# A change to a kernel

A Trainium2 kernel in Tile for eight cores. Each change is traced through the code before it is run; then its result is given, and at the end why.

## The inputs

From the reference program:

~~~python
kernel_name = 'mk_xattn_ffn_d1_seqx_r2_340537'
~~~

The reference program's inputs, by name, type and shape, before any split over the cores:

~~~text
x: bfloat16 [8, 512, 2048]
ctx_4096: bfloat16 [8, 512, 2048]
L0_ffn_W: bfloat16 [2048, 2048]
L0_ffn_bias: bfloat16 [2048]
L0_ffn_A: bfloat16 [16, 16, 2048]
L0_ffn_Bf: bfloat16 [16, 2048, 16]
L0_ffn_coeffs: bfloat16 [16]
L0_ffn_scales: bfloat16 [16]
~~~

## The kernel

This version passes the check below.

~~~python
import numpy as np
import concourse.bass as bass
import concourse.tile as tile
from concourse import mybir
from concourse.libnrt import (
    PhysicalAddress,
    get_dma_mask_from_physical,
    logical_to_physical_core_id,
)
BF = mybir.dt.bfloat16
FH = mybir.dt.float16
F32 = mybir.dt.float32
OP = mybir.AluOpType
ACT = mybir.ActivationFunctionType
ENG = mybir.EngineType
GROUPS = [list(range(8))]
P = 128
CORES = ("core_a", "core_b", "hbm")
def input_shard_spec():
    return {
        "x": (CORES, None, None),
        "ctx_4096": (CORES, None, None),
        "L0_ffn_W": (CORES, None),
        "L0_ffn_Bf": (None, CORES, None),
    }
def _bases():
    s = 1 / np.sqrt(512.0)
    ks = np.concatenate([[256], np.arange(1, 256)])[None, :]
    cyc, odd = 2 * np.pi * ks / 512, 2 * np.pi * (2 * np.arange(256)[None, :] + 1) / 1024
    j = np.arange(256)[:, None]
    h = np.where(j == 0, 0.5, 1.0)
    FC, FS, NC, NS = (s * f(w * (j - 255.5)) for w in (cyc, odd) for f in (np.cos, np.sin))
    KC, KS, KN, KM = (s * f(w * j) * h for w in (cyc, odd) for f in (np.cos, np.sin))
    FC[:, 0] = 0
    KS[:, 0] = 0
    dc = np.zeros((256, 128))
    dc[:, 0] = h[:, 0] / 1024
    last = np.zeros((128, 128))
    last[0, 0] = 0.5
    wr = np.where(ks.T == 256, 1.0, 2.0)
    t = np.arange(256)[None, :] + 0.5
    IC, IS = wr * np.cos(cyc.T * t), -wr * np.sin(cyc.T * t)
    IC[0] = 0
    HC, HS = np.cos(odd.T * t), -np.sin(odd.T * t)
    fold = lambda m: m.reshape(2, 128, -1).transpose(1, 0, 2).reshape(128, -1)
    fwd = np.concatenate([fold(m) for m in (FC, FS, KC, KS, dc)] + [last] + [fold(m) for m in (KN, KM, NC, NS)], 1)
    inv = np.concatenate([fold(m) for m in (IC, IS, IC / 2, IS / 2, HC, HS)], 1)
    eye = np.eye(128)
    eyes = np.concatenate([eye, eye, eye, -eye], 1)
    return (a.astype(np.float16) for a in (fwd, inv, eyes))
def kernel(tc, ins, outs):
    nc = tc.nc
    x, ctx = ins["x"], ins["ctx_4096"]
    W, A, Bf = ins["L0_ffn_W"], ins["L0_ffn_A"], ins["L0_ffn_Bf"]
    out = outs[0]
    fwd_np, inv_np, eyes_np = _bases()
    fwd_d = nc.inline_tensor(fwd_np, name="fwd_basis")
    inv_d = nc.inline_tensor(inv_np, name="inv_basis")
    eyes_d = nc.inline_tensor(eyes_np, name="eyes")
    NFW = fwd_np.shape[1]
    flip_d = nc.dram_tensor("flip", [256, 2048], FH)
    land = nc.dram_tensor("land", [4, 2, 8, P, 1024], BF)
    from contextlib import ExitStack
    with ExitStack() as es:
        pool = lambda name, bufs=1, **k: es.enter_context(tc.sbuf_pool(name=name, bufs=bufs, **k))
        const = pool("const")
        keep = pool("keep")
        small = pool("small", 4)
        mid = pool("mid")
        dbl = pool("dbl", 2)
        tri = pool("tri", 3)
        ps = es.enter_context(tc.psum_pool(name="ps", bufs=2))
        xt = keep.tile([P, 4, 2048], BF, name="xt")
        x2 = xt[:].bitcast(FH)
        wall = keep.tile([P, 8, 16, 256], FH, name="wall")
        wmine = keep.tile([P, 16, 256], FH, name="wmine")
        fwd = const.tile([P, NFW], FH, name="fwd")
        inv = const.tile([P, 6, 2, 256], FH, name="inv")
        eyes = const.tile([P, 512], FH, name="eyes")
        vl = const.tile([P, 2048], BF, name="vl")
        eyeb = const.tile([P, P], BF, name="eyeb")
        bt = const.tile([P, 2, 256], FH, name="bt")
        eps = const.tile([P, 1], F32, name="eps")
        junk = const.tile([P, 1], F32, name="junk")
        avg = const.tile([P, P], FH, name="avg")
        mrow = const.tile([P, 256], FH, name="mrow")
        xi = const.tile([P, 2], mybir.dt.int32, name="xi")
        ki = const.tile([P, 2, 4], mybir.dt.int32, name="ki")
        ones = const.tile([1, P], FH, name="ones")
        yi = const.tile([P, 2], mybir.dt.int32, name="yi")
        mv1 = const.tile([P, 4, 2], F32, name="mv1")
        rs1 = const.tile([P, 4], F32, name="rs1")
        mr1 = const.tile([P, 4], F32, name="mr1")
        wa = wall[:, 0:2].rearrange("p a j o -> p (a j o)").bitcast(BF).rearrange("p (i d) -> p i d", i=4)
        jk = wall[:, 2, 0:8].rearrange("p j o -> p (j o)")
        tt, ts = nc.vector.tensor_tensor, nc.vector.tensor_scalar
        at = bass.IndirectOffsetOnAxis
        nc.vector.memset(eps[:], 1e-5)
        nc.vector.memset(avg[:], -1 / 2048.0)
        nc.vector.memset(ones[:], 1.0)
        nc.scalar.activation(junk[:], eps[:], ACT.Sqrt)
        nc.gpsimd.iota(xi[:], pattern=[[-P, 2]], base=511, channel_multiplier=-1)
        for j in range(2):
            nc.sync.dma_start(out=xt[:, j, :], in_=x[0, j * P : (j + 1) * P, :])
            nc.gpsimd.indirect_dma_start(out=xt[:, 2 + j, :], out_offset=None, in_=x[0], in_offset=at(ap=xi[:, j : j + 1], axis=0))
        nc.gpsimd.iota(ki[:], pattern=[[-P * 4, 2], [1, 4]], base=1020, channel_multiplier=-4)
        nc.gpsimd.iota(yi[:], pattern=[[-P, 2]], base=255, channel_multiplier=-1)
        kts = []
        def load_ctx(c):
            kt = dbl.tile([P, 4, 512], BF, name="kt")
            nc.sync.dma_start(out=kt[:, 0:2, :], in_=ctx[0, 255:511, c * 512 : (c + 1) * 512].rearrange("(j p) f -> p j f", p=P))
            for j in range(2):
                nc.gpsimd.indirect_dma_start(
                    out=kt[:, 2 + j, :],
                    out_offset=None,
                    in_=ctx[0].rearrange("r (c f) -> (r c) f", c=4),
                    in_offset=at(ap=ki[:, j, c : c + 1], axis=0),
                )
            kts.append(kt)
        nc.sync.dma_start(out=vl[:], in_=ctx[0, 511, :].partition_broadcast(P))
        load_ctx(0)
        nc.sync.dma_start(out=fwd[:, 0:2432], in_=fwd_d[:, 0:2432])
        nc.sync.dma_start(out=inv[:], in_=inv_d[:, :].rearrange("p (m t f) -> p m t f", m=6, t=2))
        load_ctx(1)
        nc.sync.dma_start(out=fwd[:, 2432:NFW], in_=fwd_d[:, 2432:NFW])
        nc.sync.dma_start(out=eyes[:], in_=eyes_d[:, :])
        bfl = small.tile([P, 2, 256], BF, name="bfl", bufs=1)
        cw = small.tile([P, 2, 2], BF, name="cw", bufs=1)
        wv = small.tile([P, 2], F32, name="wv", bufs=1)
        nc.sync.dma_start(out=wa[:, 0:2, :], in_=W[:, :].rearrange("(h p) d -> p h d", p=P))
        for h in range(2):
            nc.sync.dma_start(
                out=bfl[:, h, :].rearrange("p (e r) -> p e r", e=16),
                in_=Bf[:, h * P : (h + 1) * P, :].rearrange("e o r -> o e r"),
            )
            for i, nm in enumerate(("L0_ffn_coeffs", "L0_ffn_scales")):
                src = ins[nm][h * 8 : (h + 1) * 8].unsqueeze(1).unsqueeze(2).to_broadcast([8, 16, 1])
                nc.sync.dma_start(out=cw[:, h, i : i + 1], in_=src)
        nc.sync.dma_start(out=wa[:, 2:4, :], in_=A[:, :, :].rearrange("e r d -> (e r) d").rearrange("(h p) d -> p h d", p=P))
        FC, FS, KC, KS, KN, KM, NC, NS = range(8)
        fb = lambda m, t, f: fwd[:, m * 512 + (m >= 4) * 384 + t * 256 + f * P :][:, 0:P]
        IC, IS, GC, GS, HC, HS = range(6)
        vl2 = vl[:].bitcast(FH)
        def dft(dst, m, src, extra=()):
            pt = ps.tile([P, 2, 512], F32, name="dftps", tag="a")
            for f in range(2):
                mms = [(fb(m, t, f), src[:, t, :]) for t in range(2)] + (list(extra) if f == 0 else [])
                for i, (a, b) in enumerate(mms):
                    nc.tensor.matmul(pt[:, f, :], lhsT=a, rhs=b, start=(i == 0), stop=(i == len(mms) - 1))
            nc.scalar.copy(dst, pt[:])
        KF, K, QF, Q, S = ([None] * 4 for _ in range(5))
        def k_fold(c, eng):
            cs = slice(c * 512, (c + 1) * 512)
            kt = kts[c]
            nc.scalar.mul(vl2[:, cs], vl[:, cs], 2.0)
            ke, ko = mid.tile([P, 2, 512], FH, name="ke"), kt[:, 0:2, :].bitcast(FH)
            KF[c] = ke, ko
            eng.tensor_tensor(out=ke[:], in0=kt[:, 0:2, :], in1=kt[:, 2:4, :], op=OP.add)
            eng.tensor_tensor(out=ke[:], in0=ke[:], in1=vl2[:, cs].unsqueeze(1).to_broadcast([P, 2, 512]), op=OP.subtract)
            eng.tensor_tensor(out=ko, in0=kt[:, 0:2, :], in1=kt[:, 2:4, :], op=OP.subtract)
        def k_cyc(c):
            ke, ko = KF[c]
            K[c] = kc, ks = tri.tile([P, 4, 512], FH, name="kc"), tri.tile([P, 4, 512], FH, name="ks")
            dft(kc[:, 0:2], KC, ke)
            const_part = [(fwd[:, 2048 + t * P : 2176 + t * P], ke[:, t, :]) for t in range(2)]
            const_part.append((fwd[0:1, 2304:2432], vl2[0:1, c * 512 : (c + 1) * 512]))
            dft(ks[:, 0:2], KS, ko, const_part)
        def k_odd(c):
            (ke, ko), (kc, ks) = KF[c], K[c]
            dft(kc[:, 2:4], KN, ke)
            dft(ks[:, 2:4], KM, ko)
        def q_fold(c, eng, norm=None):
            cs = slice(c * 512, (c + 1) * 512)
            xn = mid.tile([P, 4, 512], FH, name="xn")
            qe = mid.tile([P, 2, 512], FH, name="qe")
            QF[c] = qe, xn[:, 0:2, :]
            for j in range(4):
                if norm is nc.scalar:
                    nc.scalar.activation(xn[:, j, :], xt[:, j, cs], ACT.Identity, bias=mr1[:, j : j + 1], scale=rs1[:, j : j + 1])
                else:
                    ts(out=xn[:, j, :], in0=xt[:, j, cs], scalar1=mv1[:, j, 0:1], scalar2=rs1[:, j : j + 1], op0=OP.subtract, op1=OP.mult)
            eng.tensor_tensor(out=qe[:], in0=xn[:, 0:2, :], in1=xn[:, 2:4, :], op=OP.add)
            eng.tensor_tensor(out=xn[:, 0:2, :], in0=xn[:, 0:2, :], in1=xn[:, 2:4, :], op=OP.subtract)
        def q_dft(c):
            qe, qo = QF[c]
            Q[c] = qc, qs = mid.tile([P, 2, 512], FH, name="qc"), mid.tile([P, 2, 512], FH, name="qs")
            dft(qc[:], FC, qe)
            dft(qs[:], FS, qo)
        def cross(c):
            (qc, qs), (kc, ks) = Q[c], K[c]
            S[c] = s = mid.tile([P, 2, 2, 512], FH, name="S")
            tt(out=s[:, 0], in0=qc[:], in1=kc[:, 0:2], op=OP.mult)
            tt(out=s[:, 1], in0=qc[:], in1=ks[:, 0:2], op=OP.mult)
            tt(out=qc[:], in0=qs[:], in1=ks[:, 0:2], op=OP.mult)
            tt(out=s[:, 0], in0=s[:, 0], in1=qc[:], op=OP.add)
            tt(out=qs[:], in0=qs[:], in1=kc[:, 0:2], op=OP.mult)
            tt(out=s[:, 1], in0=s[:, 1], in1=qs[:], op=OP.subtract)
        scs = {}
        def corr(c, ct):
            cp = ps.tile([P, 2, 256], F32, name="cp", tag="corr")
            for m in range(2):
                for f in range(2):
                    nc.tensor.matmul(cp[:, m, :], lhsT=S[c][:, m, f, ct * P : (ct + 1) * P], rhs=inv[:, IC + m, f, :], start=(f == 0), stop=(f == 1))
            eo = dbl.tile([P, 2, 256], F32, name="eo")
            nc.scalar.copy(eo[:], cp[:])
            sc = dbl.tile([P, 2, 257], F32, name="sc")
            scs[c, ct] = sc
            flat = sc[:].rearrange("p a b -> p (a b)")
            pool_tt = nc.gpsimd.tensor_tensor
            pool_tt(out=flat[:, 1:256], in0=eo[:, 0, 0:255], in1=eo[:, 1, 0:255], op=OP.add)
            pool_tt(out=flat[:, 257:512], in0=eo[:, 0, 1:256], in1=eo[:, 1, 1:256], op=OP.subtract)
            pool_tt(out=flat[:, 512:513], in0=eo[:, 0, 255:256], in1=eo[:, 1, 255:256], op=OP.add)
            pool_tt(out=flat[:, 0:1], in0=eo[:, 0, 0:1], in1=eo[:, 1, 0:1], op=OP.subtract)
        wns = {}
        def top(c, ct):
            sc = scs[c, ct]
            rest = mid.tile([P, 2, 256], F32, name="rest")
            cp = sc[:, :, 0:256]
            m8 = small.tile([P, 8], F32, name="m8")
            n8 = small.tile([P, 8], F32, name="n8")
            nm = small.tile([P, 2], F32, name="nm")
            ex = tri.tile([P, 2, 256], FH, name="ex")
            nc.vector.max(out=m8[:], in_=cp)
            ts(out=nm[:, 0:1], in0=m8[:, 0:1], scalar1=-1.0, scalar2=None, op0=OP.mult)
            nc.scalar.activation(ex[:], cp, ACT.Exp, bias=nm[:, 0:1], scale=1.0)
            nc.vector.match_replace(out=rest[:], in_to_replace=m8[:], in_values=cp, imm_value=-3.0e38)
            nc.vector.max(out=n8[:], in_=rest[:])
            nc.vector.scalar_tensor_tensor(out=ex[:], in0=cp, scalar=n8[:, 3:4], in1=ex[:], op0=OP.is_ge, op1=OP.mult, accum_out=nm[:, 1:2])
            nc.vector.reciprocal(nm[:, 1:2], nm[:, 1:2])
            wns[c, ct] = ex, nm
        def top_scale(c, ct):
            ex, nm = wns[c, ct]
            nc.scalar.mul(ex[:], ex[:], nm[:, 1:2])
        WF = [None] * 4
        def w_fold(c, ct):
            if ct == 0:
                WF[c] = mid.tile([P, 4, 512], FH, name="wf")
            wn = wns[c, ct][0]
            wp = ps.tile([P, 4, P], F32, name="wp", tag="corr")
            for t in range(2):
                o2 = wp[:, 2 * t : 2 * t + 2, :]
                for h in range(2):
                    nc.tensor.matmul(o2, lhsT=wn[:, h, t * P : (t + 1) * P], rhs=eyes[:, h * 256 : (h + 1) * 256], start=(h == 0), stop=(h == 1))
            nc.scalar.copy(WF[c][:, :, ct * P : (ct + 1) * P], wp[:])
        WS = [None] * 4
        def w_dft(c):
            wfr = WF[c][:].rearrange("p (t e) c -> p e t c", e=2)
            WS[c] = wc, ws = mid.tile([P, 4, 512], FH, name="wc"), mid.tile([P, 4, 512], FH, name="ws")
            dft(wc[:, 0:2], FC, wfr[:, 0])
            dft(ws[:, 0:2], FS, wfr[:, 1])
            dft(wc[:, 2:4], NC, wfr[:, 0])
            dft(ws[:, 2:4], NS, wfr[:, 1])
        PR = [None] * 4
        def conv_mul(c):
            (kc, ks), (wc, ws) = K[c], WS[c]
            pr = mid.tile([P, 4, 512], FH, name="pr")
            PR[c] = pr, kc
            for h in (slice(0, 2), slice(2, 4)):
                tt(out=pr[:, h], in0=kc[:, h], in1=wc[:, h], op=OP.mult)
                tt(out=kc[:, h], in0=kc[:, h], in1=ws[:, h], op=OP.mult)
                tt(out=wc[:, h], in0=ks[:, h], in1=wc[:, h], op=OP.mult)
                tt(out=ws[:, h], in0=ks[:, h], in1=ws[:, h], op=OP.mult)
                tt(out=kc[:, h], in0=kc[:, h], in1=wc[:, h], op=OP.subtract)
                tt(out=pr[:, h], in0=pr[:, h], in1=ws[:, h], op=OP.add)
        cvs, evs, uvs = {}, {}, {}
        def conv(c, i):
            t, o = divmod(i, 2)
            re, im = PR[c]
            cv = cvs[c, i] = ps.tile([P, 512], F32, name="cv", tag="conv")
            g, h = ((GC, re), (HS, im)) if o == 0 else ((HC, re), (GS, im))
            mms = [(inv[:, m, f, t * P : (t + 1) * P], src[:, f + (2 if m >= HC else 0), :]) for m, src in (g, h) for f in range(2)]
            if o == 0:
                mms.insert(0, (ones[:], K[c][1][0:1, 0, :]))
            for k, (a, b) in enumerate(mms):
                nc.tensor.matmul(cv[:], lhsT=a, rhs=b, start=(k == 0), stop=(k == len(mms) - 1))
        def conv_out(c, i, eng=None):
            t, o = divmod(i, 2)
            if o == 0:
                evs[c, t] = mid.tile([P, 2, 512], FH, name="ev")
            ev = evs[c, t]
            nc.scalar.copy(ev[:, o, :], cvs[c, i][:])
            if o == 1:
                eng = eng or nc.gpsimd
                uv = uvs[c, t] = mid.tile([P, 2, 512], FH, name="uv")
                eng.tensor_tensor(out=uv[:, 0, :], in0=ev[:, 0, :], in1=ev[:, 1, :], op=OP.add)
                eng.tensor_tensor(out=uv[:, 1, :], in0=ev[:, 0, :], in1=ev[:, 1, :], op=OP.subtract)
        def residual(c, t):
            both = slice(t, t + 3, 2)
            cs = slice(c * 512, (c + 1) * 512)
            tt(out=x2[:, both, cs], in0=uvs[c, t][:], in1=xt[:, both, cs], op=OP.add)
        def w_small():
            tt(out=wv[:], in0=cw[:, :, 0], in1=cw[:, :, 1], op=OP.mult)
            for g in range(2):
                pt = ps.tile([P, 2, P], BF, name="pt", tag="conv")
                for h in range(2):
                    nc.tensor.transpose(pt[:, h, :], bfl[:, h, g * P : (g + 1) * P], eyeb[:])
                ts(out=bt[:, g, :].rearrange("p (h q) -> p h q", h=2), in0=pt[:], scalar1=wv[:, g : g + 1], scalar2=None, op0=OP.mult)
        def w_eff(j):
            pw = ps.tile([P, 2, 256], F32, name="pw", tag="conv")
            for k in range(2):
                ds = slice((j + k) * P, (j + k + 1) * P)
                for g in range(2):
                    nc.tensor.matmul(pw[:, k, :], lhsT=wa[:, 2 + g, ds], rhs=bt[:, g, :], start=(g == 0), stop=False)
                for h in range(2):
                    nc.tensor.matmul(pw[:, k, h * P : (h + 1) * P], lhsT=wa[:, h, ds], rhs=eyes[:, 0:P], start=False, stop=(h == 1))
            nc.scalar.copy(wmine[:, j : j + 2, :], pw[:])
        def w_centre():
            pm = ps.tile([P, 256], F32, name="pm", tag="conv")
            for j in range(16):
                nc.tensor.matmul(pm[:], lhsT=avg[:], rhs=wmine[:, j, :], start=(j == 0), stop=(j == 15))
            nc.scalar.copy(mrow[:], pm[:])
            for j in range(0, 16, 4):
                nc.gpsimd.tensor_tensor(out=wmine[:, j : j + 4, :], in0=wmine[:, j : j + 4, :], in1=mrow[:].unsqueeze(1).to_broadcast([P, 4, 256]), op=OP.add)
        def w_gather():
            with tc.collective(replica_groups=GROUPS, shared_outs=[wall[:]], sems=1) as cc:
                inc = cc.remote_dma_broadcast_einops(
                    wall[:].rearrange("p r j o -> p r (j o)"),
                    wmine[:].rearrange("p j o -> p (j o)"),
                    remote_sem=cc.sems[0],
                    repeat="R p f -> S p R f",
                )
                cc.wait_inc(cc.sems[0], inc, acquire=[wall[:]])
        order = ExitStack()
        order.enter_context(tc.manual_schedule(engines={ENG.PE, ENG.Activation, ENG.DVE}))
        sm = small.tile([P, 2], F32, name="sm")
        nc.scalar.activation(jk, xt[:, 2, :], ACT.Square, accum_out=sm[:, 1:2])
        nc.scalar.activation(jk, xt[:, 2, :], ACT.Identity, accum_out=sm[:, 0:1])
        for j in (0, 1, 3):
            st = small.tile([P, 4, 6], F32, name="st")
            for c in range(4):
                nc.vector.bn_stats(out=st[:, c, :], in_=xt[:, j, c * 512 : (c + 1) * 512])
            nc.vector.bn_aggr(out=mv1[:, j, :], in_=st[:])
        k_fold(0, nc.vector)
        ts(out=sm[:], in0=sm[:], scalar1=1 / 2048.0, scalar2=None, op0=OP.mult)
        nc.vector.tensor_copy(mv1[:, 2, 0:1], sm[:, 0:1])
        tt(out=mv1[:, 2, 1:2], in0=sm[:, 0:1], in1=sm[:, 0:1], op=OP.mult)
        tt(out=mv1[:, 2, 1:2], in0=sm[:, 1:2], in1=mv1[:, 2, 1:2], op=OP.subtract)
        nc.scalar.activation(rs1[:], mv1[:, :, 1], ACT.Sqrt, bias=eps[:], scale=1.0)
        nc.scalar.activation(junk[:], rs1[:, 0:1], ACT.Exp, scale=0.0)
        nc.vector.reciprocal(rs1[:], rs1[:])
        nc.vector.scalar_tensor_tensor(out=mr1[:], in0=mv1[:, :, 0], scalar=-1.0, in1=rs1[:], op0=OP.mult, op1=OP.mult)
        q_fold(0, nc.vector)
        k_cyc(0)
        q_dft(0)
        k_odd(0)
        q_fold(1, nc.vector)
        k_fold(1, nc.vector)
        cross(0)
        k_cyc(1)
        nc.vector.tensor_copy(eyeb[:], eyes[:, 0:P])
        corr(0, 0)
        corr(0, 1)
        load_ctx(2)
        for c in range(4):
            for i in range(4):
                if c > 0 and i > 0:
                    conv_out(c - 1, i - 1)
                if i < 2:
                    corr(c, i + 2)
                if i == 1 and c < 2:
                    k_fold(c + 2, nc.gpsimd)
                    q_fold(c + 2, nc.vector, nc.scalar)
                top(c, i)
                if i > 0:
                    w_fold(c, i - 1)
                if c > 0:
                    conv(c - 1, i)
                elif i == 0:
                    k_odd(1)
                elif i == 1:
                    q_dft(1)
                    load_ctx(3)
                    w_small()
                else:
                    for j in range(4):
                        w_eff(8 * i - 16 + 2 * j)
                top_scale(c, i)
            if c > 0:
                conv_out(c - 1, 3)
                residual(c - 1, 0)
            w_fold(c, 3)
            if c == 3:
                nc.scalar.activation(junk[:], wns[3, 3][1][:, 1:2], ACT.Sqrt)
            w_dft(c)
            if c < 3:
                cross(c + 1)
            if c > 0:
                residual(c - 1, 1)
            conv_mul(c)
            if c == 0:
                w_centre()
                w_gather()
            if c < 2:
                k_cyc(c + 2)
            if c < 3:
                corr(c + 1, 0)
            if c < 2:
                k_odd(c + 2)
            if c < 3:
                corr(c + 1, 1)
            if c < 2:
                q_dft(c + 2)
        bias = vl
        nc.sync.dma_start(out=bias[:], in_=ins["L0_ffn_bias"][:].partition_broadcast(P))
        xT = lambda l: wmine[:, (l % 2) * 8 : (l % 2) * 8 + 8, :].rearrange("p a (b q) -> p (a b) q", b=2)
        def transp(l, j0, n):
            tp = ps.tile([P, n, P], FH, name="tp", tag="corr")
            for j in range(n):
                nc.tensor.transpose(tp[:, j, :], x2[:, l, (j0 + j) * P : (j0 + j + 1) * P], eyes[:, 0:P])
            nc.scalar.copy(xT(l)[:, j0 : j0 + n, :], tp[:])
        def ffn(fp, l, o0, js):
            for o in range(0, fp.shape[1]):
                for j in js:
                    nc.tensor.matmul(
                        fp[:, o, :].rearrange("p (r o) -> p r o", o=256),
                        lhsT=xT(l)[:, j, :],
                        rhs=wall[:, (o0 + o * 512) // 256 : (o0 + o * 512) // 256 + 2, j, :],
                        start=(j == 0),
                        stop=(j == 15),
                    )
        def rstd2(l):
            mv = small.tile([P, 4], F32, name="mv2")
            st = small.tile([P, 4, 6], F32, name="st")
            for c in range(4):
                nc.vector.bn_stats(out=st[:, c, :], in_=x2[:, l, c * 512 : (c + 1) * 512])
            nc.vector.bn_aggr(out=mv[:, 0:2], in_=st[:])
            nc.scalar.activation(mv[:, 3:4], mv[:, 1:2], ACT.Sqrt, bias=eps[:], scale=1.0)
            nc.vector.reciprocal(mv[:, 3:4], mv[:, 3:4])
            return mv
        def add_bias(l):
            nc.gpsimd.tensor_tensor(out=x2[:, l, :], in0=x2[:, l, :], in1=bias[:], op=OP.add)
        def finish_cols(cc, fp, mv, l, o0, n, sem):
            ob = mid.tile([P, 2048], BF, name="ob", tag=("wc", "ws")[o0 // 1024])
            os_ = slice(o0, o0 + n)
            nc.vector.scalar_tensor_tensor(out=ob[:, 0:n], in0=fp.rearrange("p a b -> p (a b)")[:, 0:n], scalar=mv[:, 3:4], in1=x2[:, l, os_], op0=OP.mult, op1=OP.add)
            ls = slice(l * P, (l + 1) * P)
            ld = land[l, o0 // 1024]
            for arm in tc.SwitchCoreId([ENG.Pool, ENG.SP], n=128):
                r = arm.logical % 8
                base = arm.logical - r
                phys = lambda q: logical_to_physical_core_id(base + q, arm.node_id_4, trn_type="TRN2")
                if r == 0:
                    if l == 0 and o0 == 0:
                        cc.wait_entry_barrier(synchronizes=[land[:]])
                    tot = sum(bin(get_dma_mask_from_physical(phys(q), arm.pa.phys)).count("1") for q in range(1, 8))
                    nc.sync.dma_start(out=out[0, ls, os_], in_=ob[:, 0:n])
                    cc.wait_inc(sem, tot, acquire=[ld])
                    for q in range(1, 8):
                        nc.sync.dma_start(out=out[q, ls, os_], in_=ld[q])
                else:
                    dp = PhysicalAddress.from_phys(phys(0), node_id=arm.node_id_4)
                    cc.remote_dma(
                        ld[r],
                        ob[:, 0:n],
                        remote_sem=sem,
                        pid=dp.pnc,
                        routing_id=dp.rid,
                        dma_engine_mask=get_dma_mask_from_physical(arm.pa.phys, dp.phys),
                    )
        with tc.collective(replica_groups=GROUPS, shared_outs=[land[:]], sems=8) as cc:
            fps = [ps.tile([P, 2, 512], F32, name="fp", tag="a") for _ in range(2)]
            transp(0, 0, 8)
            transp(0, 8, 4)
            ffn(fps[0], 0, 0, range(12))
            transp(1, 0, 8)
            transp(1, 8, 4)
            ffn(fps[1], 0, 1024, range(12))
            conv(3, 0)
            conv_out(3, 0)
            conv(3, 1)
            conv_out(3, 1, nc.vector)
            residual(3, 0)
            conv(3, 2)
            conv_out(3, 2)
            transp(0, 12, 4)
            conv(3, 3)
            conv_out(3, 3, nc.vector)
            residual(3, 1)
            mv = rstd2(0)
            add_bias(0)
            nc.sync.dma_start(out=flip_d[:, :].rearrange("(t p) d -> p t d", p=P), in_=x2[:, 2:4, :])
            for j in range(2):
                nc.gpsimd.indirect_dma_start(out=x2[:, 2 + j, :], out_offset=None, in_=flip_d[:, :], in_offset=at(ap=yi[:, j : j + 1], axis=0))
            ffn(fps[0], 0, 0, range(12, 16))
            transp(1, 12, 4)
            finish_cols(cc, fps[0][:], mv, 0, 0, 1024, cc.sems[0])
            ffn(fps[1], 0, 1024, range(12, 16))
            finish_cols(cc, fps[1][:], mv, 0, 1024, 1024, cc.sems[1])
            for l in range(1, 4):
                mv = rstd2(l)
                add_bias(l)
                for oh in range(2):
                    if oh == 1 and l < 3:
                        transp(l + 1, 0, 8)
                        transp(l + 1, 8, 8)
                    fp = ps.tile([P, 2, 512], F32, name="fp", tag="a")
                    ffn(fp, l, oh * 1024, range(16))
                    finish_cols(cc, fp[:], mv, l, oh * 1024, 1024, cc.sems[l * 2 + oh])
        order.close()
~~~

## The check

Each version is built for the chip and then run in the instruction-level simulator with its race detector on. The run must end, and the outputs must be finite and agree with the reference within bounds. A version can fail by a data race, a semaphore race, a deadlock, NaN or inf, wrong values, a read of memory that it has not written, or a refusal by the build. The simulator fills memory that was never written with NaN and refuses most reads of bytes that still belong to an earlier tile. Tile gives a tile its slot at its first write; tiles of one tag take their slots in the order in which the code first writes them, while other ready work may be reordered; a deadlock over slots is found when the kernel is built. The race detector takes semaphore waits and drains, with what follows from them, as order. Queue order serves between TensorE's matmuls and transposes, except in the row-tile case below; on another engine it does not order a compute instruction's write after an earlier compute instruction's read, whatever the distance. It also counts as data races, when nothing orders them, two engines on one PSUM bank and 32-partition quadrant, reads included; two matmuls from different row tiles of one tiling mode into one bank and quadrant; and two Pool instructions in which different Q7 cores both read or both write the same 16 partitions, the cores being counted from each operand's start partition. A wait on an engine's compute instruction covers its earlier compute instructions. Most reads of SBUF or PSUM bytes last written under another tensor's name are refused, padding included.

## Change 1, to the kernel above

~~~diff
--- before.py
+++ after.py
@@ -69,6 +69,7 @@
         mid = pool("mid")
         dbl = pool("dbl", 2)
         tri = pool("tri", 3)
+        quad = pool("quad", 4)
         ps = es.enter_context(tc.psum_pool(name="ps", bufs=2))
         xt = keep.tile([P, 4, 2048], BF, name="xt")
         x2 = xt[:].bitcast(FH)
@@ -90,7 +91,6 @@
         yi = const.tile([P, 2], mybir.dt.int32, name="yi")
         mv1 = const.tile([P, 4, 2], F32, name="mv1")
         rs1 = const.tile([P, 4], F32, name="rs1")
-        mr1 = const.tile([P, 4], F32, name="mr1")
         wa = wall[:, 0:2].rearrange("p a j o -> p (a j o)").bitcast(BF).rearrange("p (i d) -> p i d", i=4)
         jk = wall[:, 2, 0:8].rearrange("p j o -> p (j o)")
         tt, ts = nc.vector.tensor_tensor, nc.vector.tensor_scalar
@@ -116,27 +116,29 @@
                     in_=ctx[0].rearrange("r (c f) -> (r c) f", c=4),
                     in_offset=at(ap=ki[:, j, c : c + 1], axis=0),
                 )
+            nc.sync.dma_start(out=vl[:, c * 512 : (c + 1) * 512], in_=ctx[0, 511, c * 512 : (c + 1) * 512].partition_broadcast(P))
             kts.append(kt)
-        nc.sync.dma_start(out=vl[:], in_=ctx[0, 511, :].partition_broadcast(P))
         load_ctx(0)
-        nc.sync.dma_start(out=fwd[:, 0:2432], in_=fwd_d[:, 0:2432])
-        nc.sync.dma_start(out=inv[:], in_=inv_d[:, :].rearrange("p (m t f) -> p m t f", m=6, t=2))
+        nc.gpsimd.dma_start(out=fwd[:, 0:2432], in_=fwd_d[:, 0:2432])
+        nc.gpsimd.dma_start(out=inv[:, 0:2], in_=inv_d[:, 0:1024].rearrange("p (m t f) -> p m t f", m=2, t=2))
         load_ctx(1)
-        nc.sync.dma_start(out=fwd[:, 2432:NFW], in_=fwd_d[:, 2432:NFW])
-        nc.sync.dma_start(out=eyes[:], in_=eyes_d[:, :])
+        nc.gpsimd.dma_start(out=fwd[:, 2432:NFW], in_=fwd_d[:, 2432:NFW])
         bfl = small.tile([P, 2, 256], BF, name="bfl", bufs=1)
         cw = small.tile([P, 2, 2], BF, name="cw", bufs=1)
         wv = small.tile([P, 2], F32, name="wv", bufs=1)
-        nc.sync.dma_start(out=wa[:, 0:2, :], in_=W[:, :].rearrange("(h p) d -> p h d", p=P))
-        for h in range(2):
-            nc.sync.dma_start(
-                out=bfl[:, h, :].rearrange("p (e r) -> p e r", e=16),
-                in_=Bf[:, h * P : (h + 1) * P, :].rearrange("e o r -> o e r"),
-            )
-            for i, nm in enumerate(("L0_ffn_coeffs", "L0_ffn_scales")):
-                src = ins[nm][h * 8 : (h + 1) * 8].unsqueeze(1).unsqueeze(2).to_broadcast([8, 16, 1])
-                nc.sync.dma_start(out=cw[:, h, i : i + 1], in_=src)
-        nc.sync.dma_start(out=wa[:, 2:4, :], in_=A[:, :, :].rearrange("e r d -> (e r) d").rearrange("(h p) d -> p h d", p=P))
+        def load_weights():
+            nc.scalar.dma_start(out=eyes[:], in_=eyes_d[:, :])
+            nc.scalar.dma_start(out=wa[:, 0:2, :], in_=W[:, :].rearrange("(h p) d -> p h d", p=P))
+            for h in range(2):
+                nc.scalar.dma_start(
+                    out=bfl[:, h, :].rearrange("p (e r) -> p e r", e=16),
+                    in_=Bf[:, h * P : (h + 1) * P, :].rearrange("e o r -> o e r"),
+                )
+                for i, nm in enumerate(("L0_ffn_coeffs", "L0_ffn_scales")):
+                    src = ins[nm][h * 8 : (h + 1) * 8].unsqueeze(1).unsqueeze(2).to_broadcast([8, 16, 1])
+                    nc.scalar.dma_start(out=cw[:, h, i : i + 1], in_=src)
+            nc.scalar.dma_start(out=wa[:, 2:4, :], in_=A[:, :, :].rearrange("e r d -> (e r) d").rearrange("(h p) d -> p h d", p=P))
+            nc.scalar.dma_start(out=inv[:, 2:6], in_=inv_d[:, 1024:3072].rearrange("p (m t f) -> p m t f", m=4, t=2))
         FC, FS, KC, KS, KN, KM, NC, NS = range(8)
         fb = lambda m, t, f: fwd[:, m * 512 + (m >= 4) * 384 + t * 256 + f * P :][:, 0:P]
         IC, IS, GC, GS, HC, HS = range(6)
@@ -149,15 +151,19 @@
                     nc.tensor.matmul(pt[:, f, :], lhsT=a, rhs=b, start=(i == 0), stop=(i == len(mms) - 1))
             nc.scalar.copy(dst, pt[:])
         KF, K, QF, Q, S = ([None] * 4 for _ in range(5))
-        def k_fold(c, eng):
+        def k_fold(c, eng, parts=range(3)):
             cs = slice(c * 512, (c + 1) * 512)
             kt = kts[c]
-            nc.scalar.mul(vl2[:, cs], vl[:, cs], 2.0)
-            ke, ko = mid.tile([P, 2, 512], FH, name="ke"), kt[:, 0:2, :].bitcast(FH)
-            KF[c] = ke, ko
-            eng.tensor_tensor(out=ke[:], in0=kt[:, 0:2, :], in1=kt[:, 2:4, :], op=OP.add)
-            eng.tensor_tensor(out=ke[:], in0=ke[:], in1=vl2[:, cs].unsqueeze(1).to_broadcast([P, 2, 512]), op=OP.subtract)
-            eng.tensor_tensor(out=ko, in0=kt[:, 0:2, :], in1=kt[:, 2:4, :], op=OP.subtract)
+            if 0 in parts:
+                nc.scalar.mul(vl2[:, cs], vl[:, cs], 2.0)
+                KF[c] = mid.tile([P, 2, 512], FH, name="ke"), kt[:, 0:2, :].bitcast(FH)
+            ke, ko = KF[c]
+            if 0 in parts:
+                eng.tensor_tensor(out=ke[:], in0=kt[:, 0:2, :], in1=kt[:, 2:4, :], op=OP.add)
+            if 1 in parts:
+                eng.tensor_tensor(out=ko, in0=kt[:, 0:2, :], in1=kt[:, 2:4, :], op=OP.subtract)
+            if 2 in parts:
+                eng.tensor_tensor(out=ke[:], in0=ke[:], in1=vl2[:, cs].unsqueeze(1).to_broadcast([P, 2, 512]), op=OP.subtract)
         def k_cyc(c):
             ke, ko = KF[c]
             K[c] = kc, ks = tri.tile([P, 4, 512], FH, name="kc"), tri.tile([P, 4, 512], FH, name="ks")
@@ -169,18 +175,15 @@
             (ke, ko), (kc, ks) = KF[c], K[c]
             dft(kc[:, 2:4], KN, ke)
             dft(ks[:, 2:4], KM, ko)
-        def q_fold(c, eng, norm=None):
+        def q_fold(c):
             cs = slice(c * 512, (c + 1) * 512)
             xn = mid.tile([P, 4, 512], FH, name="xn")
             qe = mid.tile([P, 2, 512], FH, name="qe")
             QF[c] = qe, xn[:, 0:2, :]
             for j in range(4):
-                if norm is nc.scalar:
-                    nc.scalar.activation(xn[:, j, :], xt[:, j, cs], ACT.Identity, bias=mr1[:, j : j + 1], scale=rs1[:, j : j + 1])
-                else:
-                    ts(out=xn[:, j, :], in0=xt[:, j, cs], scalar1=mv1[:, j, 0:1], scalar2=rs1[:, j : j + 1], op0=OP.subtract, op1=OP.mult)
-            eng.tensor_tensor(out=qe[:], in0=xn[:, 0:2, :], in1=xn[:, 2:4, :], op=OP.add)
-            eng.tensor_tensor(out=xn[:, 0:2, :], in0=xn[:, 0:2, :], in1=xn[:, 2:4, :], op=OP.subtract)
+                ts(out=xn[:, j, :], in0=xt[:, j, cs], scalar1=mv1[:, j, 0:1], scalar2=rs1[:, j : j + 1], op0=OP.subtract, op1=OP.mult)
+            tt(out=qe[:], in0=xn[:, 0:2, :], in1=xn[:, 2:4, :], op=OP.add)
+            tt(out=xn[:, 0:2, :], in0=xn[:, 0:2, :], in1=xn[:, 2:4, :], op=OP.subtract)
         def q_dft(c):
             qe, qo = QF[c]
             Q[c] = qc, qs = mid.tile([P, 2, 512], FH, name="qc"), mid.tile([P, 2, 512], FH, name="qs")
@@ -192,8 +195,8 @@
             tt(out=s[:, 0], in0=qc[:], in1=kc[:, 0:2], op=OP.mult)
             tt(out=s[:, 1], in0=qc[:], in1=ks[:, 0:2], op=OP.mult)
             tt(out=qc[:], in0=qs[:], in1=ks[:, 0:2], op=OP.mult)
+            tt(out=qs[:], in0=qs[:], in1=kc[:, 0:2], op=OP.mult)
             tt(out=s[:, 0], in0=s[:, 0], in1=qc[:], op=OP.add)
-            tt(out=qs[:], in0=qs[:], in1=kc[:, 0:2], op=OP.mult)
             tt(out=s[:, 1], in0=s[:, 1], in1=qs[:], op=OP.subtract)
         scs = {}
         def corr(c, ct):
@@ -203,7 +206,7 @@
                     nc.tensor.matmul(cp[:, m, :], lhsT=S[c][:, m, f, ct * P : (ct + 1) * P], rhs=inv[:, IC + m, f, :], start=(f == 0), stop=(f == 1))
             eo = dbl.tile([P, 2, 256], F32, name="eo")
             nc.scalar.copy(eo[:], cp[:])
-            sc = dbl.tile([P, 2, 257], F32, name="sc")
+            sc = quad.tile([P, 2, 257], F32, name="sc")
             scs[c, ct] = sc
             flat = sc[:].rearrange("p a b -> p (a b)")
             pool_tt = nc.gpsimd.tensor_tensor
@@ -212,22 +215,28 @@
             pool_tt(out=flat[:, 512:513], in0=eo[:, 0, 255:256], in1=eo[:, 1, 255:256], op=OP.add)
             pool_tt(out=flat[:, 0:1], in0=eo[:, 0, 0:1], in1=eo[:, 1, 0:1], op=OP.subtract)
         wns = {}
-        def top(c, ct):
-            sc = scs[c, ct]
-            rest = mid.tile([P, 2, 256], F32, name="rest")
-            cp = sc[:, :, 0:256]
-            m8 = small.tile([P, 8], F32, name="m8")
-            n8 = small.tile([P, 8], F32, name="n8")
-            nm = small.tile([P, 2], F32, name="nm")
-            ex = tri.tile([P, 2, 256], FH, name="ex")
-            nc.vector.max(out=m8[:], in_=cp)
-            ts(out=nm[:, 0:1], in0=m8[:, 0:1], scalar1=-1.0, scalar2=None, op0=OP.mult)
-            nc.scalar.activation(ex[:], cp, ACT.Exp, bias=nm[:, 0:1], scale=1.0)
-            nc.vector.match_replace(out=rest[:], in_to_replace=m8[:], in_values=cp, imm_value=-3.0e38)
-            nc.vector.max(out=n8[:], in_=rest[:])
-            nc.vector.scalar_tensor_tensor(out=ex[:], in0=cp, scalar=n8[:, 3:4], in1=ex[:], op0=OP.is_ge, op1=OP.mult, accum_out=nm[:, 1:2])
-            nc.vector.reciprocal(nm[:, 1:2], nm[:, 1:2])
-            wns[c, ct] = ex, nm
+        def top(c, cts):
+            ws = []
+            for ct in cts:
+                m8, n8 = small.tile([P, 8], F32, name="m8"), small.tile([P, 8], F32, name="n8")
+                nm = small.tile([P, 2], F32, name="nm")
+                ex = quad.tile([P, 2, 256], FH, name="ex")
+                rest = dbl.tile([P, 2, 256], F32, name="rest")
+                wns[c, ct] = ex, nm
+                ws.append((scs[c, ct][:, :, 0:256], m8, n8, nm, ex, rest))
+            for cp, m8, n8, nm, ex, rest in ws:
+                nc.vector.max(out=m8[:], in_=cp)
+            for cp, m8, n8, nm, ex, rest in ws:
+                ts(out=nm[:, 0:1], in0=m8[:, 0:1], scalar1=-1.0, scalar2=None, op0=OP.mult)
+                nc.scalar.activation(ex[:], cp, ACT.Exp, bias=nm[:, 0:1], scale=1.0)
+            for cp, m8, n8, nm, ex, rest in ws:
+                nc.vector.match_replace(out=rest[:], in_to_replace=m8[:], in_values=cp, imm_value=-3.0e38)
+            for cp, m8, n8, nm, ex, rest in ws:
+                nc.vector.max(out=n8[:], in_=rest[:])
+            for cp, m8, n8, nm, ex, rest in ws:
+                nc.vector.scalar_tensor_tensor(out=ex[:], in0=cp, scalar=n8[:, 3:4], in1=ex[:], op0=OP.is_ge, op1=OP.mult, accum_out=nm[:, 1:2])
+            for cp, m8, n8, nm, ex, rest in ws:
+                nc.vector.reciprocal(nm[:, 1:2], nm[:, 1:2])
         def top_scale(c, ct):
             ex, nm = wns[c, ct]
             nc.scalar.mul(ex[:], ex[:], nm[:, 1:2])
@@ -255,7 +264,7 @@
             (kc, ks), (wc, ws) = K[c], WS[c]
             pr = mid.tile([P, 4, 512], FH, name="pr")
             PR[c] = pr, kc
-            for h in (slice(0, 2), slice(2, 4)):
+            for h in (slice(0, 4),) if c < 3 else (slice(0, 2), slice(2, 4)):
                 tt(out=pr[:, h], in0=kc[:, h], in1=wc[:, h], op=OP.mult)
                 tt(out=kc[:, h], in0=kc[:, h], in1=ws[:, h], op=OP.mult)
                 tt(out=wc[:, h], in0=ks[:, h], in1=wc[:, h], op=OP.mult)
@@ -284,10 +293,10 @@
                 uv = uvs[c, t] = mid.tile([P, 2, 512], FH, name="uv")
                 eng.tensor_tensor(out=uv[:, 0, :], in0=ev[:, 0, :], in1=ev[:, 1, :], op=OP.add)
                 eng.tensor_tensor(out=uv[:, 1, :], in0=ev[:, 0, :], in1=ev[:, 1, :], op=OP.subtract)
-        def residual(c, t):
+        def residual(c, t, eng):
             both = slice(t, t + 3, 2)
             cs = slice(c * 512, (c + 1) * 512)
-            tt(out=x2[:, both, cs], in0=uvs[c, t][:], in1=xt[:, both, cs], op=OP.add)
+            eng.tensor_tensor(out=x2[:, both, cs], in0=uvs[c, t][:], in1=xt[:, both, cs], op=OP.add)
         def w_small():
             tt(out=wv[:], in0=cw[:, :, 0], in1=cw[:, :, 1], op=OP.mult)
             for g in range(2):
@@ -310,40 +319,46 @@
                 nc.tensor.matmul(pm[:], lhsT=avg[:], rhs=wmine[:, j, :], start=(j == 0), stop=(j == 15))
             nc.scalar.copy(mrow[:], pm[:])
             for j in range(0, 16, 4):
-                nc.gpsimd.tensor_tensor(out=wmine[:, j : j + 4, :], in0=wmine[:, j : j + 4, :], in1=mrow[:].unsqueeze(1).to_broadcast([P, 4, 256]), op=OP.add)
+                tt(out=wmine[:, j : j + 4, :], in0=wmine[:, j : j + 4, :], in1=mrow[:].unsqueeze(1).to_broadcast([P, 4, 256]), op=OP.add)
+        gathers = ExitStack()
         def w_gather():
-            with tc.collective(replica_groups=GROUPS, shared_outs=[wall[:]], sems=1) as cc:
-                inc = cc.remote_dma_broadcast_einops(
-                    wall[:].rearrange("p r j o -> p r (j o)"),
-                    wmine[:].rearrange("p j o -> p (j o)"),
-                    remote_sem=cc.sems[0],
-                    repeat="R p f -> S p R f",
-                )
-                cc.wait_inc(cc.sems[0], inc, acquire=[wall[:]])
+            cc = gathers.enter_context(tc.collective(replica_groups=GROUPS, shared_outs=[wall[:]], sems=1))
+            inc = cc.remote_dma_broadcast_einops(
+                wall[:].rearrange("p r j o -> p r (j o)"),
+                wmine[:].rearrange("p j o -> p (j o)"),
+                remote_sem=cc.sems[0],
+                repeat="R p f -> S p R f",
+            )
+            return lambda: cc.wait_inc(cc.sems[0], inc, acquire=[wall[:]])
         order = ExitStack()
+        pool_order = ExitStack()
         order.enter_context(tc.manual_schedule(engines={ENG.PE, ENG.Activation, ENG.DVE}))
+        pool_order.enter_context(tc.manual_schedule(engines={ENG.Pool}))
         sm = small.tile([P, 2], F32, name="sm")
         nc.scalar.activation(jk, xt[:, 2, :], ACT.Square, accum_out=sm[:, 1:2])
         nc.scalar.activation(jk, xt[:, 2, :], ACT.Identity, accum_out=sm[:, 0:1])
+        load_weights()
         for j in (0, 1, 3):
             st = small.tile([P, 4, 6], F32, name="st")
             for c in range(4):
                 nc.vector.bn_stats(out=st[:, c, :], in_=xt[:, j, c * 512 : (c + 1) * 512])
             nc.vector.bn_aggr(out=mv1[:, j, :], in_=st[:])
-        k_fold(0, nc.vector)
         ts(out=sm[:], in0=sm[:], scalar1=1 / 2048.0, scalar2=None, op0=OP.mult)
         nc.vector.tensor_copy(mv1[:, 2, 0:1], sm[:, 0:1])
         tt(out=mv1[:, 2, 1:2], in0=sm[:, 0:1], in1=sm[:, 0:1], op=OP.mult)
         tt(out=mv1[:, 2, 1:2], in0=sm[:, 1:2], in1=mv1[:, 2, 1:2], op=OP.subtract)
         nc.scalar.activation(rs1[:], mv1[:, :, 1], ACT.Sqrt, bias=eps[:], scale=1.0)
         nc.scalar.activation(junk[:], rs1[:, 0:1], ACT.Exp, scale=0.0)
+        k_fold(0, nc.vector)
         nc.vector.reciprocal(rs1[:], rs1[:])
-        nc.vector.scalar_tensor_tensor(out=mr1[:], in0=mv1[:, :, 0], scalar=-1.0, in1=rs1[:], op0=OP.mult, op1=OP.mult)
-        q_fold(0, nc.vector)
+        q_fold(0)
+        warm = ps.tile([P, 512], F32, name="warm", tag="conv")
+        for i in range(24):
+            nc.tensor.matmul(warm[:], lhsT=avg[:], rhs=xt[:, i // 12, (i % 4) * 512 : (i % 4 + 1) * 512], start=True, stop=True)
         k_cyc(0)
         q_dft(0)
+        q_fold(1)
         k_odd(0)
-        q_fold(1, nc.vector)
         k_fold(1, nc.vector)
         cross(0)
         k_cyc(1)
@@ -352,54 +367,63 @@
         corr(0, 1)
         load_ctx(2)
         for c in range(4):
-            for i in range(4):
-                if c > 0 and i > 0:
-                    conv_out(c - 1, i - 1)
-                if i < 2:
-                    corr(c, i + 2)
-                if i == 1 and c < 2:
-                    k_fold(c + 2, nc.gpsimd)
-                    q_fold(c + 2, nc.vector, nc.scalar)
-                top(c, i)
-                if i > 0:
-                    w_fold(c, i - 1)
+            corr(c, 2)
+            corr(c, 3)
+            if c < 2:
+                k_fold(c + 2, nc.gpsimd, [0])
+            top(c, (0, 1))
+            for i in range(2):
                 if c > 0:
                     conv(c - 1, i)
+                    conv_out(c - 1, i)
                 elif i == 0:
                     k_odd(1)
-                elif i == 1:
+                    load_ctx(3)
+                else:
                     q_dft(1)
-                    load_ctx(3)
                     w_small()
+                top_scale(c, i)
+            if c < 2:
+                k_fold(c + 2, nc.gpsimd, [1, 2])
+            top(c, (2, 3))
+            for i in range(2):
+                w_fold(c, i)
+            for i in range(2, 4):
+                if c > 0:
+                    conv(c - 1, i)
+                    conv_out(c - 1, i)
                 else:
                     for j in range(4):
                         w_eff(8 * i - 16 + 2 * j)
                 top_scale(c, i)
-            if c > 0:
-                conv_out(c - 1, 3)
-                residual(c - 1, 0)
-            w_fold(c, 3)
+            for i in range(2, 4):
+                w_fold(c, i)
             if c == 3:
                 nc.scalar.activation(junk[:], wns[3, 3][1][:, 1:2], ACT.Sqrt)
+            if c > 0:
+                residual(c - 1, 0, nc.gpsimd)
             w_dft(c)
             if c < 3:
                 cross(c + 1)
-            if c > 0:
-                residual(c - 1, 1)
-            conv_mul(c)
+            if c < 2:
+                q_fold(c + 2)
             if c == 0:
                 w_centre()
-                w_gather()
+                gathered = w_gather()
             if c < 2:
                 k_cyc(c + 2)
+            conv_mul(c)
             if c < 3:
                 corr(c + 1, 0)
+                corr(c + 1, 1)
+            if c > 0:
+                residual(c - 1, 1, nc.gpsimd)
             if c < 2:
                 k_odd(c + 2)
-            if c < 3:
-                corr(c + 1, 1)
-            if c < 2:
                 q_dft(c + 2)
+        pool_order.close()
+        gathered()
+        gathers.close()
         bias = vl
         nc.sync.dma_start(out=bias[:], in_=ins["L0_ffn_bias"][:].partition_broadcast(P))
         xT = lambda l: wmine[:, (l % 2) * 8 : (l % 2) * 8 + 8, :].rearrange("p a (b q) -> p (a b) q", b=2)
@@ -469,13 +493,13 @@
             conv_out(3, 0)
             conv(3, 1)
             conv_out(3, 1, nc.vector)
-            residual(3, 0)
+            residual(3, 0, nc.vector)
             conv(3, 2)
             conv_out(3, 2)
             transp(0, 12, 4)
             conv(3, 3)
             conv_out(3, 3, nc.vector)
-            residual(3, 1)
+            residual(3, 1, nc.vector)
             mv = rstd2(0)
             add_bias(0)
             nc.sync.dma_start(out=flip_d[:, :].rearrange("(t p) d -> p t d", p=P), in_=x2[:, 2:4, :])
~~~

### Trace

**Step 1. The hunks, in order.**
- A pool `quad` (4 bufs) is added and `mr1` is removed.
- `load_ctx` now loads a slice of `vl` per chunk. The `fwd` and `inv[:, 0:2]` loads go to the Pool queue, and the weights, `eyes` and `inv[:, 2:6]` go to the ACT queue in `load_weights`.
- `k_fold` is split into parts 0, 1, 2, with `ko` now before the `vl2` subtraction.
- `q_fold` runs only on DVE; `cross` swaps two lines.
- `sc` and `ex` move to `quad`, `rest` moves to `dbl`, and `top` takes pairs.
- `conv_mul` runs whole for c < 3.
- `residual` takes an engine.
- `w_centre` adds on DVE; `w_gather` returns its wait.
- A second `manual_schedule` fixes Pool order, and 24 `warm` matmuls use tag `conv`.
- The main loop is reordered, with `residual(c - 1, t, nc.gpsimd)`; the gather's wait follows the loop.
- The tail residuals name `nc.vector`.

**Step 2. Space.** `sc` grows by two slots of 2056 B, `ex` by one of 1024 B and `rest` by one of 2048 B. Approximate totals per partition: keep 90112, const 22800, small 2100, mid 36864, dbl 16384, tri 24576, quad 12400. The sum is about 205200 B. The Trainium skill's SBUF page gives about 208 KiB usable, 212992 B, so roughly 7.7 KB remains. It fits.

**Step 3. Loads.** Is every byte of `vl`, `inv` and `fwd` written before it is read? `vl` slice c is loaded in `load_ctx(c)`, before `nc.scalar.mul(vl2[:, cs], vl[:, cs], 2.0)` in `k_fold(c)`. The `inv` columns 0:1024 are m = 0, 1 (2 × 2 × 256), and 1024:3072 are m = 2..5. `load_weights()` precedes the uses of `eyes`, `wa` and `bfl` in code. Covered.

**Step 4. `k_fold` parts.** Part 1 overwrites `kt[:, 0:2]` through `ko`. Part 0's add has already read it, and part 2 reads only `ke` and `vl2`. The values are unchanged.

**Step 5. `warm`.** The tile is [P, 512] fp32, one bank, in tag `conv` (2 bufs). Tags `a` (4 banks), `corr` (2) and `conv` (2) make 8. The operands `avg` (fp16) and `xt` (bf16) mix types as `w_eff` does with `wa` and `bt`. Nobody reads `warm`, so its slot frees after its last matmul.

**Step 6. `ke` at c = 0.** `k_fold(2, nc.gpsimd, [0])` now precedes `k_odd(1)` in code, and `ke` has one slot. Can Pool's add wait for ever? It needs PE's `k_odd(1)` matmuls. PE holds corr(0,2), corr(0,3), k_odd(1), which need `ke(1)` from DVE and tag-`a` slots that ACT frees. ACT's copies that free them, those of `k_cyc(1)`, come ahead of the `exp` of sc(0,0) and sc(0,1), written by Pool earlier in its queue. There is no cycle. `load_ctx(3)` follows on Pool and waits for `kt(1)`, also released by `k_odd(1)`.

**Step 7. c = 0, rest.** DVE runs top, `w_small`, top, cross(1), q_fold(2), the `wmine` adds, conv_mul(0). The adds need `mrow` from ACT, which needs `pm` from PE after w_dft(0); both precede k_cyc(2) on their queues. Pool then issues the gather, then corr(1,0) and corr(1,1). No earlier Pool operation needs a later one.

**Step 8. Pool order at c = 1.** With ENG.Pool in a manual schedule, Pool's instructions keep code order. By hand:
1. `corr(1,2)`, `corr(1,3)`: the `pool_tt` adds.
2. `k_fold(3)` part 0: `ke(3)`, needing k_odd(2), which is already earlier on PE.
3. `conv_out(0,0)` makes `ev(0,0)`, with an ACT copy only. `conv_out(0,1)` then runs `eng = eng or nc.gpsimd`, and Pool writes `uv(0,0)`, the first tile of that tag.
4. `k_fold(3)` parts 1, 2.
5. `conv_out(0,2)`: an ACT copy into `ev(0,1)`; its slot is free once step 3's Pool operations finish.
6. `conv_out(0,3)`: i = 3 gives t = 1, o = 1, so `uv = uvs[c, t] = mid.tile([P, 2, 512], FH, name="uv")` is a new tile, and Pool's `eng.tensor_tensor(out=uv[:, 0, :], ...)` is its first write.
7. After both w_folds: `residual(c - 1, 0, nc.gpsimd)`, that is `residual(0,0)` on Pool, which reads `uvs[0, 0]`.

**Step 9. How many slots does `uv` have?** `mid = pool("mid")` takes the default `bufs=1`, and the `uv` line gives no other count. So `uv(0,1)` needs the slot that `uv(0,0)` holds. `uv(0,0)` is released only after all its accessors, and its last reader is `residual(0,0)`.

**Step 10. The cycle.** Item 6 waits for the slot, which item 7 must free. Item 7 stands behind item 6 on the same ordered Pool queue. Could another reader or order free it? The only use of `uvs` outside `conv_out` is `eng.tensor_tensor(out=x2[:, both, cs], in0=uvs[c, t][:], ...)` in `residual`, so nothing else ends the tile's life. Could the scheduler move `residual(0,0)` forward? The loop runs before `pool_order.close()`, so Pool may not be reordered there. Could the tag have a slot per tile? Tiles of one tag share `bufs` slots, and `uv` tiles share one name and one variable.

**Step 11. Why the earlier version did not meet this.** There the code order was the same, `conv_out(c - 1, 3)` then `residual(c - 1, 0)`. But the residual was `tt`, on DVE, and the `uv` write was on Pool. DVE could run residual(0,0) while Pool waited. The change puts both on Pool and fixes Pool's order, so the separation is gone. In the tail, `conv_out(3, 1, nc.vector)`, `residual(3, 0, nc.vector)` and then `conv_out(3, 3, nc.vector)` stand in a good order.

**Step 12. Remaining places.** `residual(c - 1, 1, nc.gpsimd)` is in a harmless position: its `uv` is read before the next iteration writes another. The `quad` tags hold four tiles for four `ct`, released by `top` and `w_fold` before the next chunk needs them. The gather's wait precedes the first `ffn` read of `wall`. The `tc.collective` internals are not printed, so nothing is concluded about a context held open across `pool_order.close()`.

**Step 13. Forecast.** The one fault found is certain on every schedule. At c = 1, Pool's first write of `uv(0,1)` waits for a slot that only Pool's later `residual(0,0)` can release. It is a slot cycle, expected to be reported as a deadlock while the kernel is built, before any value or race can be examined. The other suspicions closed or rest on unseen code.

Verdict before the run: it deadlocks (chance of passing: 4 in 100).

### Result

The version deadlocked.

~~~text
concourse.bass_interp.DeadlockException: Deadlock detected!
Tile uv_865 (needed by I-866, InstTensorTensor from kernel.py::294) is waiting for a slot of tag 'uv' (without tag= or offset=, a tile's tag is its name) of pool 'mid' (bufs=1); all of that tag's slots are held by uv_807.
Tile eo_1003 (needed by I-1004, InstTensorCopy from kernel.py::208) is waiting for a slot of tag 'eo' (without tag= or offset=, a tile's tag is its name) of pool 'dbl' (bufs=2); all of that tag's slots are held by eo_952, eo_964.
If the tiles on a line above must be live at the same time, raise bufs= for their tag or give some of them another tag.
Core 0, ins I-867, InstTensorTensor from kernel.py::295 deadlocked waiting for instruction I-866, InstTensorTensor from kernel.py::294 to start in instruction I-867
Core 0, ins I-881, InstTensorTensor from kernel.py::299 deadlocked waiting for instruction I-867, InstTensorTensor from kernel.py::295 to start in instruction I-881
Core 0, ins I-955, InstTensorTensor from kernel.py::213 deadlocked waiting for instruction I-881, InstTensorTensor from kernel.py::299 to start in instruction I-955
Core 0, ins I-956, InstTensorTensor from kernel.py::214 deadlocked waiting for instruction I-955, InstTensorTensor from kernel.py::213 to start in instruction I-956
Core 0, ins I-957, InstTensorTensor from kernel.py::215 deadlocked waiting for instruction I-956, InstTensorTensor from kernel.py::214 to start in instruction I-957
Core 0, ins I-958, InstTensorTensor from kernel.py::216 deadlocked waiting for instruction I-957, InstTensorTensor from kernel.py::215 to start in instruction I-958
Core 0, ins I-967, InstTensorTensor from kernel.py::213 deadlocked waiting for instruction I-955, InstTensorTensor from kernel.py::213 to start in instruction I-967
Core 0, ins I-967, InstTensorTensor from kernel.py::213 deadlocked waiting for instruction I-958, InstTensorTensor from kernel.py::216 to start in instruction I-967
[cut]
~~~

## Trying a fix

Steps 8 to 10 found it: I-866 (line 294) needs the one `uv` slot that uv_807 holds, while I-881 (line 299), the residual that frees it, waits behind I-867. The `eo` line follows from blocked Pool adds. Moving the residual earlier frees the slot.

~~~diff
--- before.py
+++ after.py
@@ -387,4 +387,6 @@
                 k_fold(c + 2, nc.gpsimd, [1, 2])
             top(c, (2, 3))
+            if c > 0:
+                residual(c - 1, 0, nc.gpsimd)
             for i in range(2):
                 w_fold(c, i)
@@ -401,6 +403,4 @@
             if c == 3:
                 nc.scalar.activation(junk[:], wns[3, 3][1][:, 1:2], ACT.Sqrt)
-            if c > 0:
-                residual(c - 1, 0, nc.gpsimd)
             w_dft(c)
             if c < 3:
~~~

For c = 1, 2 and 3, Pool now reads the first `uv` before it writes the second, and `residual(c - 1, 1, nc.gpsimd)` frees that one before the next chunk. No byte of space is added, and the residual needs no later work. The blocked `eo` adds then run. The remaining risk is a fault hidden so far, chiefly in the collective held open across `pool_order.close()`, or a race the build never reached. Chance of passing: 84 in 100.

The patched version passed the check.

The run confirms that the patched version builds and passes the check; it was not run on a chip. The patch cures the fault: the last read of the first `uv` is issued before the next tile's first write. It adds only the order that one slot requires and gives up no part of the change: `residual` stays on Pool. The tail has its residuals in this order already, so no other place needs mending.

## Why change 1 failed

The rule that decides the case is Tile's: a tile gets its slot at its first write, as the check states, and the slot stays held until the old tile's last accessor has run. The message agrees with the second half.

In the passing kernel the code order was the same, but the residual was a `tt` on DVE, which could read the first `uv` while Pool waited. Pool's order was not fixed there either.

On a chip. The build stops while the instructions are being ordered, so no program exists and nothing reaches a chip.

The trace in hindsight. The forecast was right. Steps 8 to 10 decided it, and they hold.

Recounted: `keep` 90112 B, `mid` 36864 B, `dbl` 16384 B, `tri` 24576 B, and 8 PSUM banks all hold. Step 7's "Pool then issues the gather" rests on the collective's internals, which are not printed; step 12 left those open and said so. The trace named no second fault, and the run of the patched version showed none.

The patched version keeps `quad`, `warm` and the gather's wait after the loop, so its pass settles the doubts about space, load order and the context held open across `pool_order.close()` under this check.

To carry over. When a reader of a tile moves onto the engine that first writes the tile due to take its slot (with `bufs=1`, the tag's next tile), and that engine's order is fixed, check that the last read of the old tile is issued before the first write of the new one.
